# A change to a kernel

A Trainium2 kernel in Tile for eight cores. Each change is traced through the code before it is run; then its result is given, and at the end why.

## The inputs

From the reference program:

~~~python
kernel_name = 'mk_adj_ffn_d1_adj_r2_af4866'
~~~

The reference program's inputs, by name, type and shape, before any split over the cores:

~~~text
x: bfloat16 [4096, 128]
adj: bfloat16 [4096, 4096]
L0_gnn_h0: bfloat16 [4096, 128]
L0_gnn_a: bfloat16 [256, 1]
L0_gnn_temp: bfloat16 [5]
L0_ffn_gamma: bfloat16 [128]
L0_ffn_beta: bfloat16 [128]
L0_ffn_Wr: bfloat16 [128, 8]
L0_ffn_br: bfloat16 [8]
L0_ffn_W1: bfloat16 [8, 128, 256]
L0_ffn_b1: bfloat16 [8, 256]
L0_ffn_W2: bfloat16 [8, 256, 128]
L0_ffn_b2: bfloat16 [8, 128]
~~~

## The kernel

This version passes the check below.

~~~python
from concourse import mybir
F32 = mybir.dt.float32
BF = mybir.dt.bfloat16
ACTF = mybir.ActivationFunctionType
ALU = mybir.AluOpType
GROUPS = [list(range(8))]
EPS = 1e-5
THRESH = 1e-6
def input_shard_spec():
    rows = ("core_a", "core_b", "hbm")
    return {
        "x": (rows, None),
        "adj": (rows, None),
        "L0_gnn_h0": (rows, None),
    }
def gather(tc, every, mine):
    with tc.collective(replica_groups=GROUPS, shared_outs=[every], sems=1) as cc:
        inc = cc.remote_dma_broadcast_einops(every, mine, remote_sem=cc.sems[0], repeat="R p c -> S p R c")
        cc.wait_inc(cc.sems[0], inc, acquire=[every])
def kernel(tc, ins, outs):
    nc = tc.nc
    V, S, G, T = nc.vector, nc.scalar, nc.gpsimd, nc.tensor
    x_d, adj_d, h0_d = ins["x"], ins["adj"], ins["L0_gnn_h0"]
    out_d = outs[0]
    with tc.sbuf_pool(name="c", bufs=1) as cp, tc.sbuf_pool(name="w", bufs=2) as wp:
        x = cp.tile([128, 4, 128], BF, name="x")
        nc.sync.dma_start(out=x[:], in_=x_d[:, :].rearrange("(p t) f -> p t f", t=4))
        a2 = cp.tile([128, 2], BF, name="a2")
        S.dma_start(out=a2[:], in_=ins["L0_gnn_a"][:, :].rearrange("(k f) o -> f (k o)", k=2))
        adj = cp.tile([128, 8, 4, 512], BF, name="adj")
        adj_v = adj_d[:, :].rearrange("(p t) (r c) -> p t r c", t=4, r=8)
        for r in range(8):
            (nc.sync if r % 2 == 0 else S).dma_start(out=adj[:, r], in_=adj_v[:, :, r, :])
        temp = cp.tile([128, 5], BF, name="temp")
        nc.sync.dma_start(out=temp[:], in_=ins["L0_gnn_temp"][:].partition_broadcast(128))
        h0 = cp.tile([128, 4, 128], BF, name="h0")
        nc.sync.dma_start(out=h0[:], in_=h0_d[:, :].rearrange("(p t) f -> p t f", t=4))
        w1 = cp.tile([128, 8, 256], BF, name="w1")
        nc.sync.dma_start(out=w1[:], in_=ins["L0_ffn_W1"][:, :, :].rearrange("e d h -> d e h"))
        w2 = cp.tile([128, 8, 2, 128], BF, name="w2")
        nc.sync.dma_start(out=w2[:], in_=ins["L0_ffn_W2"][:, :, :].rearrange("e (p k) d -> p e k d", k=2))
        b1 = cp.tile([128, 8, 2], BF, name="b1")
        nc.sync.dma_start(out=b1[:], in_=ins["L0_ffn_b1"][:, :].rearrange("e (p k) -> p e k", k=2))
        b2 = cp.tile([128, 8, 128], BF, name="b2")
        G.memset(b2[:], 0.0)
        nc.sync.dma_start(out=b2[0:1], in_=ins["L0_ffn_b2"][:, :].unsqueeze(0))
        gb = cp.tile([128, 2], BF, name="gb")
        nc.sync.dma_start(out=gb[:, 0:1], in_=ins["L0_ffn_gamma"][:].unsqueeze(1))
        nc.sync.dma_start(out=gb[:, 1:2], in_=ins["L0_ffn_beta"][:].unsqueeze(1))
        wr = cp.tile([128, 8], BF, name="wr")
        nc.sync.dma_start(out=wr[:], in_=ins["L0_ffn_Wr"][:, :])
        br = cp.tile([128, 8], BF, name="br")
        nc.sync.dma_start(out=br[:], in_=ins["L0_ffn_br"][:].partition_broadcast(128))
        idf = cp.tile([128, 128], F32, name="idf")
        idb = cp.tile([128, 128], BF, name="idb")
        G.memset(idf[:], 0.0)
        G.affine_select(out=idf[:], in_=idf[:], compare_op=ALU.not_equal, fill=1.0, base=0,
                        pattern=[[-1, 128]], channel_multiplier=1)
        G.tensor_copy(idb[:], idf[:])
        one0 = cp.tile([128, 128], BF, name="one0")
        G.memset(one0[:], 0.0)
        G.memset(one0[0:1, :], 1.0)
        epst = cp.tile([128, 2], F32, name="epst")
        V.memset(epst[:, 0:1], EPS)
        V.memset(epst[:, 1:2], EPS * EPS)
        S.preload_act_table_set("natural_log_exp_and_others")
        def stats(src, name):
            st = wp.tile([128, 4, 6], F32, name=name + "s")
            mv = cp.tile([128, 4, 2], F32, name=name + "mv")
            for t in range(4):
                V.bn_stats(out=st[:, t], in_=src[:, t])
            for t in range(4):
                V.bn_aggr(out=mv[:, t], in_=st[:, t])
            return mv
        mv = stats(x, "ln1")
        rstd = cp.tile([128, 4], F32, name="rstd")
        S.activation(rstd[:], mv[:, :, 1], ACTF.Ln, bias=epst[:, 0:1])
        S.activation(rstd[:], rstd[:], ACTF.Exp, scale=-0.5)
        minef = cp.tile([128, 262], F32, name="minef")
        mine = minef[:].bitcast(BF)
        xl = mine[:, 0:516].rearrange("p (t c) -> p t c", t=4)
        for t in range(4):
            V.tensor_scalar(xl[:, t, 0:128], x[:, t], mv[:, t, 0:1], rstd[:, t:t + 1], ALU.subtract, ALU.mult)
        V.memset(xl[:, :, 128:129], 1.0)
        f2v = minef[:, 258:262]
        pT = cp.tile([128, 32, 512], BF, name="pT")
        everyf = cp.tile([128, 8, 262], F32, name="everyf")
        every = everyf[:].bitcast(BF)
        feat = cp.tile([128, 4, 128], F32, name="feat")
        featb = cp.tile([128, 512], BF, name="featb")
        every2 = cp.tile([128, 8, 512], BF, name="every2")
        base = cp.tile([128, 4, 128], F32, name="base")
        alpha = cp.tile([128, 4], F32, name="alpha")
        x2 = cp.tile([128, 4, 128], F32, name="x2")
        with tc.psum_pool(name="pacc", bufs=1) as pacc, tc.psum_pool(name="ptr", bufs=3) as ptr:
            with tc.psum_pool(name="pms", bufs=1) as pms:
                xlT = cp.tile([128, 512], BF, name="xlT")
                ps = pms.tile([128, 4, 128], BF, name="ps")
                for t in range(4):
                    T.transpose(ps[:, t], xl[:, t, 0:128], idb[:])
                V.tensor_copy(xlT[:], ps[:].rearrange("p t c -> p (t c)"))
                psf = pms.tile([128, 4], F32, name="ps")
                for t in range(4):
                    T.matmul(psf[:, t:t + 1], lhsT=xlT[:, t * 128:(t + 1) * 128], rhs=a2[:, 1:2], start=True, stop=True)
                V.tensor_copy(f2v, psf[:])
                R = cp.tile([128, 512], BF, name="R")
                psr = pms.tile([128, 512], F32, name="ps")
                T.matmul(psr[:], lhsT=a2[:, 0:1].to_broadcast([128, 128]), rhs=xlT[:], start=True, stop=True)
                S.activation(R[:], psr[:], ACTF.Exp, scale=0.8)
            gather(tc, everyf[:], minef[:])
            ev1 = every[:, :, 0:516].rearrange("p r (t c) -> p r t c", t=4)
            f2a = everyf[:, :, 258:262]
            B1 = cp.tile([128, 8, 4], F32, name="B1")
            B2 = cp.tile([128, 8, 4], F32, name="B2")
            S.activation(B1[:], f2a, ACTF.Exp)
            S.activation(B2[:], f2a, ACTF.Exp, scale=0.2)
            coe = cp.tile([128, 5], F32, name="coe")
            S.activation(coe[:], temp[:], ACTF.Exp, scale=-1.0)
            V.tensor_scalar(coe[:], coe[:], 1.0, None, ALU.add)
            V.reciprocal(coe[:], coe[:])
            acc = [pacc.tile([128, 512], F32, name=f"acc{t}") for t in range(4)]
            def front(g):
                r, h = g // 2, g % 2
                pt = ptr.tile([128, 2, 512], BF, name="pt")
                av = adj[:, r].rearrange("p t (q m) -> p t q m", m=4)
                for k in range(2):
                    for t in range(4):
                        T.transpose(pt[:, k, t * 128:(t + 1) * 128], av[:, t, :, 2 * h + k], idb[:])
                tmp = wp.tile([128, 2, 512], BF, name="tmp", bufs=3)
                for k in range(2):
                    m = 2 * h + k
                    V.tensor_scalar(tmp[:, k], R[:], B1[:, r, m:m + 1], B2[:, r, m:m + 1], ALU.mult, ALU.max)
                j = 4 * r + 2 * h
                V.tensor_tensor(pT[:, j:j + 2], tmp[:], pt[:], ALU.mult)
            def back(g):
                for k in range(2):
                    j = 2 * g + k
                    r, m = j // 4, j % 4
                    for t in range(4):
                        w = pT[:, j, t * 128:(t + 1) * 128]
                        T.matmul(acc[t][:, 0:129], lhsT=w, rhs=ev1[:, r, m], start=(j == 0), stop=(j == 31),
                                 skip_group_check=True)
                        T.matmul(acc[t][:, 256:384], lhsT=w, rhs=w, start=False, stop=(j == 31),
                                 skip_group_check=True)
            for g in range(18):
                if g < 16:
                    front(g)
                if g >= 2:
                    back(g - 2)
            rl = cp.tile([128, 4], F32, name="rl")
            rs = cp.tile([128, 4], F32, name="rs")
            for t in range(4):
                V.reciprocal(rl[:, t:t + 1], acc[t][:, 128:129])
                dj = wp.tile([128, 128], F32, name="dj")
                V.scalar_tensor_tensor(dj[:], acc[t][:, 256:384], 0.5, idf[:], ALU.mult, ALU.mult,
                                       accum_out=rs[:, t:t + 1])
            V.tensor_tensor(rs[:], rs[:], rl[:], ALU.mult)
            V.tensor_tensor(rs[:], rs[:], rl[:], ALU.mult)
            cc_ = cp.tile([128, 4], F32, name="cc_")
            om = cp.tile([128, 5], F32, name="om")
            V.tensor_scalar(om[:], coe[:], -1.0, 1.0, ALU.mult, ALU.add)
            V.tensor_scalar(cc_[:], rs[:], -1.0, om[:, 2:3], ALU.mult, ALU.add)
            vt = cp.tile([128, 4, 128], F32, name="vt")
            for t in range(4):
                V.tensor_scalar(vt[:, t], xl[:, t, 0:128], cc_[:, t:t + 1], None, ALU.mult)
            for t in range(4):
                V.scalar_tensor_tensor(vt[:, t], acc[t][:, 0:128], rl[:, t:t + 1], vt[:, t], ALU.mult, ALU.add)
            V.tensor_scalar(feat[:], vt[:], THRESH, -THRESH, ALU.min, ALU.max)
            V.tensor_tensor(featb[:], vt[:].rearrange("p t c -> p (t c)"), feat[:].rearrange("p t c -> p (t c)"),
                            ALU.subtract)
            gather(tc, every2[:], featb[:])
            V.tensor_tensor(feat[:], vt[:], feat[:], ALU.subtract)
            kk = cp.tile([128, 4], F32, name="kk")
            c01 = cp.tile([128, 2], F32, name="c01")
            V.tensor_tensor(c01[:, 0:1], om[:, 1:2], coe[:, 0:1], ALU.mult)
            V.tensor_tensor(c01[:, 1:2], om[:, 1:2], om[:, 0:1], ALU.mult)
            V.tensor_scalar(kk[:], rs[:], coe[:, 1:2], c01[:, 0:1], ALU.mult, ALU.add)
            V.tensor_scalar(alpha[:], kk[:], coe[:, 3:4], None, ALU.mult)
            V.tensor_scalar(alpha[:], alpha[:], -1.0, coe[:, 1:2], ALU.mult, ALU.add)
            V.tensor_tensor(alpha[:], alpha[:], rl[:], ALU.mult)
            V.scalar_tensor_tensor(base[:], h0[:], c01[:, 1:2], x[:], ALU.mult, ALU.add)
            for t in range(4):
                V.scalar_tensor_tensor(base[:, t], feat[:, t], kk[:, t:t + 1], base[:, t], ALU.mult, ALU.add)
            ev2 = every2[:].rearrange("p r (t c) -> p r t c", t=4)
            for t in range(4):
                for j in range(32):
                    T.matmul(acc[t][:, 0:128], lhsT=pT[:, j, t * 128:(t + 1) * 128], rhs=ev2[:, j // 4, j % 4],
                             start=(j == 0), stop=(j == 31))
                V.scalar_tensor_tensor(x2[:, t], acc[t][:, 0:128], alpha[:, t:t + 1], base[:, t], ALU.mult, ALU.add)
        mv2 = stats(x2, "ln2")
        rstd2 = cp.tile([128, 4], F32, name="rstd2")
        S.activation(rstd2[:], mv2[:, :, 1], ACTF.Ln, scale=1.0 + EPS, bias=epst[:, 1:2])
        S.activation(rstd2[:], rstd2[:], ACTF.Exp, scale=-0.5)
        S.preload_act_table_set("gelu_and_others")
        gbf = cp.tile([128, 2], F32, name="gbf")
        V.tensor_copy(gbf[:], gb[:])
        wrf = cp.tile([128, 8], F32, name="wrf")
        V.tensor_copy(wrf[:], wr[:])
        xc = cp.tile([128, 4, 128], F32, name="xc")
        xnf = cp.tile([128, 512], F32, name="xnf")
        xnb = cp.tile([128, 512], BF, name="xnb")
        ww = cp.tile([128, 4, 8], F32, name="ww")
        y = cp.tile([128, 4, 128], F32, name="y")
        outb = cp.tile([128, 512], BF, name="outb")
        allo = cp.tile([128, 8, 512], BF, name="allo")
        with tc.psum_pool(name="px", bufs=1) as px, tc.psum_pool(name="ph", bufs=3) as ph, \
                tc.psum_pool(name="py", bufs=2) as py:
            pxt = px.tile([128, 4, 128], F32, name="pxt")
            for t in range(4):
                V.tensor_scalar(xc[:, t], x2[:, t], mv2[:, t, 0:1], rstd2[:, t:t + 1], ALU.subtract, ALU.mult)
                T.transpose(pxt[:, t], xc[:, t], idf[:])
            pf = pxt[:].rearrange("p t c -> p (t c)")
            S.activation(xnb[:], pf, ACTF.Identity, scale=gbf[:, 0:1], bias=gbf[:, 1:2])
            V.tensor_scalar(xnf[:], pf, gbf[:, 0:1], gbf[:, 1:2], ALU.mult, ALU.add)
            plg = px.tile([128, 4, 8], F32, name="plg")
            for t in range(4):
                T.matmul(plg[:, t], lhsT=xnf[:, t * 128:(t + 1) * 128], rhs=wrf[:], start=True, stop=True)
            lg = cp.tile([128, 4, 8], F32, name="lg")
            V.tensor_tensor(lg[:], plg[:], br[:].unsqueeze(1).to_broadcast([128, 4, 8]), ALU.add)
            m8 = cp.tile([128, 4, 8], F32, name="m8")
            for t in range(4):
                V.max(out=m8[:, t], in_=lg[:, t])
            dd = cp.tile([128, 4], F32, name="dd")
            V.tensor_tensor(dd[:], m8[:, :, 0], m8[:, :, 1], ALU.subtract)
            S.activation(dd[:], dd[:], ACTF.Tanh, scale=0.5)
            wa = cp.tile([128, 4], F32, name="wa")
            wb = cp.tile([128, 4], F32, name="wb")
            V.tensor_scalar(wa[:], dd[:], 0.5, 0.5, ALU.mult, ALU.add)
            V.tensor_scalar(wb[:], dd[:], -0.5, 0.5, ALU.mult, ALU.add)
            w2t = cp.tile([128, 4, 8], F32, name="w2t")
            for t in range(4):
                V.tensor_scalar(ww[:, t], lg[:, t], m8[:, t, 0:1], wa[:, t:t + 1], ALU.is_equal, ALU.mult)
                V.tensor_scalar(w2t[:, t], lg[:, t], m8[:, t, 1:2], wb[:, t:t + 1], ALU.is_equal, ALU.mult)
            V.tensor_tensor(ww[:], ww[:], w2t[:], ALU.add)
            for e in range(8):
                hT = []
                for k in range(2):
                    p = ph.tile([128, 512], F32, name="p")
                    wv = w1[:, e].rearrange("d (q m) -> d q m", m=2)[:, :, k]
                    T.matmul(p[:], lhsT=wv, rhs=xnb[:], start=True, stop=True)
                    h = wp.tile([128, 512], BF, name=f"h{k}")
                    S.activation(h[:], p[:], ACTF.Gelu, bias=b1[:, e, k:k + 1])
                    hT.append(h)
                yp = py.tile([128, 4, 128], F32, name="yp")
                T.matmul(yp[:], lhsT=one0[:], rhs=b2[:, e].unsqueeze(1).to_broadcast([128, 4, 128]),
                         start=True, stop=False, skip_group_check=True)
                for t in range(4):
                    for k in range(2):
                        T.matmul(yp[:, t], lhsT=hT[k][:, t * 128:(t + 1) * 128], rhs=w2[:, e, k],
                                 start=False, stop=(k == 1), skip_group_check=True)
                for t in range(4):
                    prev = x2[:, t] if e == 0 else y[:, t]
                    dst = outb[:, t * 128:(t + 1) * 128] if e == 7 else y[:, t]
                    V.scalar_tensor_tensor(dst, yp[:, t], ww[:, t, e:e + 1], prev, ALU.mult, ALU.add)
        gather(tc, allo[:], outb[:])
        nc.sync.dma_start(out=out_d[:, :].rearrange("(r p t) f -> p r (t f)", r=8, t=4), in_=allo[:])
~~~

## The check

Each version is built for the chip and then run in the instruction-level simulator with its race detector on. The run must end, and the outputs must be finite and agree with the reference within bounds. A version can fail by a data race, a semaphore race, a deadlock, NaN or inf, wrong values, a read of memory that it has not written, or a refusal by the build. The simulator fills memory that was never written with NaN and refuses most reads of bytes that still belong to an earlier tile. Tile gives a tile its slot at its first write; tiles of one tag take their slots in the order in which the code first writes them, while other ready work may be reordered; a deadlock over slots is found when the kernel is built.

## Change 1, to the kernel above

~~~diff
--- before.py
+++ after.py
@@ -6,6 +6,8 @@
 GROUPS = [list(range(8))]
 EPS = 1e-5
 THRESH = 1e-6
+NPRE = 3
+EARLY = 3
 def input_shard_spec():
     rows = ("core_a", "core_b", "hbm")
     return {
@@ -13,244 +15,370 @@
         "adj": (rows, None),
         "L0_gnn_h0": (rows, None),
     }
-def gather(tc, every, mine):
+class Pinned:
+    def __init__(self, tc, eng):
+        self._tc, self._eng = tc, eng
+    def __getattr__(self, name):
+        fn = getattr(self._eng, name)
+        def call(*a, **k):
+            ins = fn(*a, **k)
+            self._tc.keep_in_program_order(ins)
+            return ins
+        return call
+def gather(tc, every, mine, after_send=None):
     with tc.collective(replica_groups=GROUPS, shared_outs=[every], sems=1) as cc:
         inc = cc.remote_dma_broadcast_einops(every, mine, remote_sem=cc.sems[0], repeat="R p c -> S p R c")
+        if after_send is not None:
+            after_send()
         cc.wait_inc(cc.sems[0], inc, acquire=[every])
 def kernel(tc, ins, outs):
     nc = tc.nc
-    V, S, G, T = nc.vector, nc.scalar, nc.gpsimd, nc.tensor
+    G = nc.gpsimd
+    V, S, T, SP = (Pinned(tc, e) for e in (nc.vector, nc.scalar, nc.tensor, nc.sync))
     x_d, adj_d, h0_d = ins["x"], ins["adj"], ins["L0_gnn_h0"]
     out_d = outs[0]
-    with tc.sbuf_pool(name="c", bufs=1) as cp, tc.sbuf_pool(name="w", bufs=2) as wp:
+    with tc.sbuf_pool(name="c", bufs=1) as cp, tc.sbuf_pool(name="w", bufs=2) as wp, \
+            tc.psum_pool(name="ps", bufs=1) as pp:
         x = cp.tile([128, 4, 128], BF, name="x")
-        nc.sync.dma_start(out=x[:], in_=x_d[:, :].rearrange("(p t) f -> p t f", t=4))
+        SP.dma_start(out=x[:], in_=x_d[:, :].rearrange("(p t) f -> p t f", t=4))
+        adj = cp.tile([128, 8, 4, 512], BF, name="adj")
+        adj_v = adj_d[:, :].rearrange("(p t) (r c) -> p t r c", t=4, r=8)
+        for r in range(NPRE):
+            SP.dma_start(out=adj[:, r], in_=adj_v[:, :, r, :])
         a2 = cp.tile([128, 2], BF, name="a2")
         S.dma_start(out=a2[:], in_=ins["L0_gnn_a"][:, :].rearrange("(k f) o -> f (k o)", k=2))
-        adj = cp.tile([128, 8, 4, 512], BF, name="adj")
-        adj_v = adj_d[:, :].rearrange("(p t) (r c) -> p t r c", t=4, r=8)
-        for r in range(8):
-            (nc.sync if r % 2 == 0 else S).dma_start(out=adj[:, r], in_=adj_v[:, :, r, :])
         temp = cp.tile([128, 5], BF, name="temp")
-        nc.sync.dma_start(out=temp[:], in_=ins["L0_gnn_temp"][:].partition_broadcast(128))
-        h0 = cp.tile([128, 4, 128], BF, name="h0")
-        nc.sync.dma_start(out=h0[:], in_=h0_d[:, :].rearrange("(p t) f -> p t f", t=4))
-        w1 = cp.tile([128, 8, 256], BF, name="w1")
-        nc.sync.dma_start(out=w1[:], in_=ins["L0_ffn_W1"][:, :, :].rearrange("e d h -> d e h"))
-        w2 = cp.tile([128, 8, 2, 128], BF, name="w2")
-        nc.sync.dma_start(out=w2[:], in_=ins["L0_ffn_W2"][:, :, :].rearrange("e (p k) d -> p e k d", k=2))
-        b1 = cp.tile([128, 8, 2], BF, name="b1")
-        nc.sync.dma_start(out=b1[:], in_=ins["L0_ffn_b1"][:, :].rearrange("e (p k) -> p e k", k=2))
-        b2 = cp.tile([128, 8, 128], BF, name="b2")
-        G.memset(b2[:], 0.0)
-        nc.sync.dma_start(out=b2[0:1], in_=ins["L0_ffn_b2"][:, :].unsqueeze(0))
-        gb = cp.tile([128, 2], BF, name="gb")
-        nc.sync.dma_start(out=gb[:, 0:1], in_=ins["L0_ffn_gamma"][:].unsqueeze(1))
-        nc.sync.dma_start(out=gb[:, 1:2], in_=ins["L0_ffn_beta"][:].unsqueeze(1))
-        wr = cp.tile([128, 8], BF, name="wr")
-        nc.sync.dma_start(out=wr[:], in_=ins["L0_ffn_Wr"][:, :])
-        br = cp.tile([128, 8], BF, name="br")
-        nc.sync.dma_start(out=br[:], in_=ins["L0_ffn_br"][:].partition_broadcast(128))
+        S.dma_start(out=temp[:], in_=ins["L0_gnn_temp"][:].partition_broadcast(128))
+        S.preload_act_table_set("exp_and_others")
         idf = cp.tile([128, 128], F32, name="idf")
         idb = cp.tile([128, 128], BF, name="idb")
-        G.memset(idf[:], 0.0)
+        ones = cp.tile([128, 128], BF, name="ones")
+        b2 = cp.tile([128, 128], BF, name="b2")
+        wwp = cp.tile([128, 4, 128], BF, name="wwp")
+        V.memset(idb[:], 0.0)
+        G.affine_select(out=idb[:], in_=idb[:], compare_op=ALU.not_equal, fill=1.0, base=0,
+                        pattern=[[-1, 128]], channel_multiplier=1)
+        V.memset(ones[:], 1.0)
+        V.memset(idf[:], 0.0)
         G.affine_select(out=idf[:], in_=idf[:], compare_op=ALU.not_equal, fill=1.0, base=0,
                         pattern=[[-1, 128]], channel_multiplier=1)
-        G.tensor_copy(idb[:], idf[:])
-        one0 = cp.tile([128, 128], BF, name="one0")
-        G.memset(one0[:], 0.0)
-        G.memset(one0[0:1, :], 1.0)
-        epst = cp.tile([128, 2], F32, name="epst")
-        V.memset(epst[:, 0:1], EPS)
-        V.memset(epst[:, 1:2], EPS * EPS)
-        S.preload_act_table_set("natural_log_exp_and_others")
-        def stats(src, name):
-            st = wp.tile([128, 4, 6], F32, name=name + "s")
-            mv = cp.tile([128, 4, 2], F32, name=name + "mv")
-            for t in range(4):
-                V.bn_stats(out=st[:, t], in_=src[:, t])
-            for t in range(4):
-                V.bn_aggr(out=mv[:, t], in_=st[:, t])
-            return mv
-        mv = stats(x, "ln1")
+        V.memset(b2[:], 0.0)
+        V.memset(wwp[:], 0.0)
+        minef = cp.tile([128, 264], F32, name="minef")
+        mine = minef[:].bitcast(BF)
+        mine_x = mine[:, 0:516].rearrange("p (t c) -> p t c", t=4)
+        everyf = cp.tile([128, 8, 264], F32, name="everyf")
+        every = everyf[:].bitcast(BF)
+        ev1 = every[:, :, 0:516].rearrange("p r (t c) -> p r t c", t=4)
+        evq = every[:, :, 516:520]
+        evC = everyf[:, :, 260:264]
+        pT = cp.tile([128, 32, 512], BF, name="pT")
+        pts = {}
+        def flip(g):
+            r, h = g // 2, g % 2
+            pt = pp.tile([128, 2, 512], BF, name="pt", bufs=3)
+            av = adj[:, r].rearrange("p t (q m) -> p t q m", m=4)
+            for k in range(2):
+                for t in range(4):
+                    T.transpose(pt[:, k, t * 128:(t + 1) * 128], av[:, t, :, 2 * h + k], idb[:])
+            pts[g] = pt
+        def stash(g):
+            S.activation(pT[:, 2 * g:2 * g + 2], pts[g][:], ACTF.Copy)
+            pts[g] = None
+        xT = cp.tile([128, 512], BF, name="xT")
+        psx = pp.tile([128, 4, 128], BF, name="ms")
+        for t in range(4):
+            T.transpose(psx[:, t], x[:, t], idb[:])
+        S.activation(xT[:], psx[:].rearrange("p t c -> p (t c)"), ACTF.Copy)
+        st = cp.tile([128, 4, 6], F32, name="st")
+        mv = cp.tile([128, 4, 2], F32, name="mv")
+        for t in range(4):
+            V.bn_stats(out=st[:, t], in_=x[:, t])
+        for t in range(4):
+            V.bn_aggr(out=mv[:, t], in_=st[:, t])
         rstd = cp.tile([128, 4], F32, name="rstd")
-        S.activation(rstd[:], mv[:, :, 1], ACTF.Ln, bias=epst[:, 0:1])
-        S.activation(rstd[:], rstd[:], ACTF.Exp, scale=-0.5)
-        minef = cp.tile([128, 262], F32, name="minef")
-        mine = minef[:].bitcast(BF)
-        xl = mine[:, 0:516].rearrange("p (t c) -> p t c", t=4)
-        for t in range(4):
-            V.tensor_scalar(xl[:, t, 0:128], x[:, t], mv[:, t, 0:1], rstd[:, t:t + 1], ALU.subtract, ALU.mult)
-        V.memset(xl[:, :, 128:129], 1.0)
-        f2v = minef[:, 258:262]
-        pT = cp.tile([128, 32, 512], BF, name="pT")
-        everyf = cp.tile([128, 8, 262], F32, name="everyf")
-        every = everyf[:].bitcast(BF)
+        G.tensor_scalar(rstd[:], mv[:, :, 1], EPS, -0.5, ALU.add, ALU.pow)
+        psf = pp.tile([128, 5, 2], F32, name="ms")
+        T.matmul(psf[:, 4], lhsT=ones[:], rhs=a2[:], start=True, stop=True)
+        for t in range(4):
+            T.matmul(psf[:, t], lhsT=xT[:, t * 128:(t + 1) * 128], rhs=a2[:], start=True, stop=True)
+        flip(0)
+        flip(1)
+        stash(0)
+        stash(1)
+        sa = cp.tile([128, 2], F32, name="sa")
+        fn = cp.tile([128, 2, 4], F32, name="fn")
+        V.tensor_copy(sa[:], psf[:, 4])
+        for k in (1, 0):
+            V.scalar_tensor_tensor(fn[:, k], mv[:, :, 0], sa[:, k:k + 1], psf[:, 0:4, k], ALU.mult, ALU.subtract)
+        V.tensor_tensor(fn[:], fn[:], rstd[:].unsqueeze(1).to_broadcast([128, 2, 4]), ALU.mult)
+        B2 = cp.tile([128, 4], F32, name="B2")
+        S.activation(B2[:], fn[:, 1], ACTF.Exp, scale=-0.2)
+        S.activation(minef[:, 260:264], fn[:, 1], ACTF.Exp, scale=-0.8)
+        S.activation(mine[:, 516:520], fn[:, 1], ACTF.Exp, scale=-0.4)
+        sc = cp.tile([128, 4], F32, name="sc")
+        V.tensor_tensor(sc[:], rstd[:], B2[:], ALU.mult)
+        V.tensor_copy(mine_x[:, :, 128], B2[:])
+        for t in range(4):
+            V.tensor_scalar(mine_x[:, t, 0:128], x[:, t], mv[:, t, 0:1], sc[:, t:t + 1], ALU.subtract, ALU.mult)
+        def release():
+            G.memset(adj[:, NPRE, 0, 0:2], 0.0)
+        gather(tc, everyf[:], minef[:], release)
+        for r in range(NPRE, 8):
+            SP.dma_start(out=adj[:, r], in_=adj_v[:, :, r, :])
+        h0 = cp.tile([128, 4, 128], BF, name="h0")
+        SP.dma_start(out=h0[:], in_=h0_d[:, :].rearrange("(p t) f -> p t f", t=4))
+        w1 = cp.tile([128, 8, 256], BF, name="w1")
+        SP.dma_start(out=w1[:], in_=ins["L0_ffn_W1"][:, :, :].rearrange("e d h -> d e h"))
+        w2 = cp.tile([128, 8, 2, 128], BF, name="w2")
+        SP.dma_start(out=w2[:], in_=ins["L0_ffn_W2"][:, :, :].rearrange("e (p k) d -> p e k d", k=2))
+        b1 = cp.tile([128, 8, 2], BF, name="b1")
+        SP.dma_start(out=b1[:], in_=ins["L0_ffn_b1"][:, :].rearrange("e (p k) -> p e k", k=2))
+        SP.dma_start(out=b2[0:8], in_=ins["L0_ffn_b2"][:, :])
+        gb = cp.tile([128, 2], BF, name="gb")
+        SP.dma_start(out=gb[:, 0:1], in_=ins["L0_ffn_gamma"][:].unsqueeze(1))
+        SP.dma_start(out=gb[:, 1:2], in_=ins["L0_ffn_beta"][:].unsqueeze(1))
+        wr = cp.tile([128, 8], BF, name="wr")
+        SP.dma_start(out=wr[:], in_=ins["L0_ffn_Wr"][:, :])
+        br = cp.tile([128, 8], BF, name="br")
+        SP.dma_start(out=br[:], in_=ins["L0_ffn_br"][:].partition_broadcast(128))
+        flip(2)
+        stash(2)
+        psr = pp.tile([128, 512], F32, name="ms")
+        for t in range(4):
+            T.matmul(psr[:, t * 128:(t + 1) * 128], lhsT=fn[:, 0, t:t + 1].to_broadcast([128, 128]), rhs=idf[:],
+                     start=True, stop=True)
+        R = cp.tile([128, 512], BF, name="R")
+        S.activation(R[:], psr[:], ACTF.Exp, scale=-0.8)
+        S.preload_act_table_set("gelu_and_others")
+        for g in range(3, 2 * NPRE):
+            flip(g)
+            stash(g)
+        coe = cp.tile([128, 5], F32, name="coe")
+        om = cp.tile([128, 5], F32, name="om")
+        S.activation(coe[:], temp[:], ACTF.Tanh, scale=0.5)
+        V.tensor_scalar(om[:], coe[:], -0.5, 0.5, ALU.mult, ALU.add)
+        V.tensor_scalar(coe[:], coe[:], 0.5, 0.5, ALU.mult, ALU.add)
+        c01 = cp.tile([128, 2], F32, name="c01")
+        V.tensor_tensor(c01[:, 0:1], om[:, 1:2], coe[:, 0:1], ALU.mult)
+        V.tensor_tensor(c01[:, 1:2], om[:, 1:2], om[:, 0:1], ALU.mult)
+        xl = cp.tile([128, 4, 128], F32, name="xl")
+        for t in range(4):
+            V.tensor_scalar(xl[:, t], x[:, t], mv[:, t, 0:1], rstd[:, t:t + 1], ALU.subtract, ALU.mult)
+        acc = [pp.tile([128, 2, 512], F32, name=f"acc{h}") for h in range(2)]
+        sqs = {}
+        def weigh(g):
+            r, h = g // 2, g % 2
+            tmp = wp.tile([128, 2, 512], BF, name="tmp", bufs=3)
+            for k in range(2):
+                V.tensor_scalar(tmp[:, k], R[:], evC[:, r, 2 * h + k:2 * h + k + 1], 1.0, ALU.mult, ALU.max)
+            dst = pT[:, 2 * g:2 * g + 2]
+            V.tensor_tensor(dst, tmp[:], dst if pts[g] is None else pts[g][:], ALU.mult)
+            sq = wp.tile([128, 2, 512], BF, name="sq", bufs=3)
+            S.activation(sq[:], dst, ACTF.Square)
+            sqs[g] = sq
+        def prop(g, t):
+            for k in range(2):
+                j = 2 * g + k
+                T.matmul(acc[t // 2][:, t % 2, 0:129], lhsT=pT[:, j, t * 128:(t + 1) * 128], rhs=ev1[:, j // 4, j % 4],
+                         start=(j == 0), stop=(j == 31), skip_group_check=True)
+        def squares(g, t):
+            for k in range(2):
+                j = 2 * g + k
+                T.matmul(acc[t // 2][:, t % 2, 129:130], lhsT=sqs[g][:, k, t * 128:(t + 1) * 128],
+                         rhs=evq[:, j // 4, j % 4:j % 4 + 1], start=False, stop=(j == 31), skip_group_check=True)
+        for g in range(16):
+            if 2 * NPRE <= g + 2 < 16:
+                flip(g + 2)
+            weigh(g)
+            if g >= 1:
+                for t in range(4):
+                    prop(g - 1, t)
+            if g >= 2:
+                for t in range(4):
+                    squares(g - 2, t)
+        for t in range(4):
+            prop(15, t)
+        for t in range(4):
+            squares(14, t)
+            squares(15, t)
+        rl = cp.tile([128, 4], F32, name="rl")
+        rs = cp.tile([128, 4], F32, name="rs")
+        ncc = cp.tile([128, 4], F32, name="ncc")
+        u = cp.tile([128, 4, 128], F32, name="u")
+        vt = cp.tile([128, 4, 128], F32, name="vt")
         feat = cp.tile([128, 4, 128], F32, name="feat")
-        featb = cp.tile([128, 512], BF, name="featb")
-        every2 = cp.tile([128, 8, 512], BF, name="every2")
+        featb = [cp.tile([128, 256], BF, name=f"featb{h}") for h in range(2)]
+        every2 = [cp.tile([128, 8, 256], BF, name=f"every2{h}") for h in range(2)]
+        for h in range(2):
+            s = slice(2 * h, 2 * h + 2)
+            V.reciprocal(rl[:, s], acc[h][:, :, 128])
+            for t in (2 * h, 2 * h + 1):
+                S.activation(u[:, t], acc[h][:, t % 2, 0:128], ACTF.Copy, scale=rl[:, t:t + 1])
+            V.scalar_tensor_tensor(rs[:, s], acc[h][:, :, 129], 0.5, rl[:, s], ALU.mult, ALU.mult)
+            V.tensor_tensor(rs[:, s], rs[:, s], rl[:, s], ALU.mult)
+            V.tensor_scalar(ncc[:, s], rs[:, s], om[:, 2:3], None, ALU.subtract)
+            for t in (2 * h, 2 * h + 1):
+                V.scalar_tensor_tensor(vt[:, t], xl[:, t], ncc[:, t:t + 1], u[:, t], ALU.mult, ALU.subtract)
+            V.tensor_scalar(feat[:, s], vt[:, s], THRESH, -THRESH, ALU.min, ALU.max)
+            V.tensor_tensor(feat[:, s], feat[:, s], vt[:, s], ALU.subtract)
+            for t in (2 * h, 2 * h + 1):
+                S.activation(featb[h][:, (t % 2) * 128:(t % 2) * 128 + 128], feat[:, t], ACTF.Copy,
+                             scale=B2[:, t:t + 1])
+            gather(tc, every2[h][:], featb[h][:])
+        kk = cp.tile([128, 4], F32, name="kk")
         base = cp.tile([128, 4, 128], F32, name="base")
         alpha = cp.tile([128, 4], F32, name="alpha")
         x2 = cp.tile([128, 4, 128], F32, name="x2")
-        with tc.psum_pool(name="pacc", bufs=1) as pacc, tc.psum_pool(name="ptr", bufs=3) as ptr:
-            with tc.psum_pool(name="pms", bufs=1) as pms:
-                xlT = cp.tile([128, 512], BF, name="xlT")
-                ps = pms.tile([128, 4, 128], BF, name="ps")
-                for t in range(4):
-                    T.transpose(ps[:, t], xl[:, t, 0:128], idb[:])
-                V.tensor_copy(xlT[:], ps[:].rearrange("p t c -> p (t c)"))
-                psf = pms.tile([128, 4], F32, name="ps")
-                for t in range(4):
-                    T.matmul(psf[:, t:t + 1], lhsT=xlT[:, t * 128:(t + 1) * 128], rhs=a2[:, 1:2], start=True, stop=True)
-                V.tensor_copy(f2v, psf[:])
-                R = cp.tile([128, 512], BF, name="R")
-                psr = pms.tile([128, 512], F32, name="ps")
-                T.matmul(psr[:], lhsT=a2[:, 0:1].to_broadcast([128, 128]), rhs=xlT[:], start=True, stop=True)
-                S.activation(R[:], psr[:], ACTF.Exp, scale=0.8)
-            gather(tc, everyf[:], minef[:])
-            ev1 = every[:, :, 0:516].rearrange("p r (t c) -> p r t c", t=4)
-            f2a = everyf[:, :, 258:262]
-            B1 = cp.tile([128, 8, 4], F32, name="B1")
-            B2 = cp.tile([128, 8, 4], F32, name="B2")
-            S.activation(B1[:], f2a, ACTF.Exp)
-            S.activation(B2[:], f2a, ACTF.Exp, scale=0.2)
-            coe = cp.tile([128, 5], F32, name="coe")
-            S.activation(coe[:], temp[:], ACTF.Exp, scale=-1.0)
-            V.tensor_scalar(coe[:], coe[:], 1.0, None, ALU.add)
-            V.reciprocal(coe[:], coe[:])
-            acc = [pacc.tile([128, 512], F32, name=f"acc{t}") for t in range(4)]
-            def front(g):
-                r, h = g // 2, g % 2
-                pt = ptr.tile([128, 2, 512], BF, name="pt")
-                av = adj[:, r].rearrange("p t (q m) -> p t q m", m=4)
-                for k in range(2):
-                    for t in range(4):
-                        T.transpose(pt[:, k, t * 128:(t + 1) * 128], av[:, t, :, 2 * h + k], idb[:])
-                tmp = wp.tile([128, 2, 512], BF, name="tmp", bufs=3)
-                for k in range(2):
-                    m = 2 * h + k
-                    V.tensor_scalar(tmp[:, k], R[:], B1[:, r, m:m + 1], B2[:, r, m:m + 1], ALU.mult, ALU.max)
-                j = 4 * r + 2 * h
-                V.tensor_tensor(pT[:, j:j + 2], tmp[:], pt[:], ALU.mult)
-            def back(g):
-                for k in range(2):
-                    j = 2 * g + k
-                    r, m = j // 4, j % 4
-                    for t in range(4):
-                        w = pT[:, j, t * 128:(t + 1) * 128]
-                        T.matmul(acc[t][:, 0:129], lhsT=w, rhs=ev1[:, r, m], start=(j == 0), stop=(j == 31),
-                                 skip_group_check=True)
-                        T.matmul(acc[t][:, 256:384], lhsT=w, rhs=w, start=False, stop=(j == 31),
-                                 skip_group_check=True)
-            for g in range(18):
-                if g < 16:
-                    front(g)
-                if g >= 2:
-                    back(g - 2)
-            rl = cp.tile([128, 4], F32, name="rl")
-            rs = cp.tile([128, 4], F32, name="rs")
-            for t in range(4):
-                V.reciprocal(rl[:, t:t + 1], acc[t][:, 128:129])
-                dj = wp.tile([128, 128], F32, name="dj")
-                V.scalar_tensor_tensor(dj[:], acc[t][:, 256:384], 0.5, idf[:], ALU.mult, ALU.mult,
-                                       accum_out=rs[:, t:t + 1])
-            V.tensor_tensor(rs[:], rs[:], rl[:], ALU.mult)
-            V.tensor_tensor(rs[:], rs[:], rl[:], ALU.mult)
-            cc_ = cp.tile([128, 4], F32, name="cc_")
-            om = cp.tile([128, 5], F32, name="om")
-            V.tensor_scalar(om[:], coe[:], -1.0, 1.0, ALU.mult, ALU.add)
-            V.tensor_scalar(cc_[:], rs[:], -1.0, om[:, 2:3], ALU.mult, ALU.add)
-            vt = cp.tile([128, 4, 128], F32, name="vt")
-            for t in range(4):
-                V.tensor_scalar(vt[:, t], xl[:, t, 0:128], cc_[:, t:t + 1], None, ALU.mult)
-            for t in range(4):
-                V.scalar_tensor_tensor(vt[:, t], acc[t][:, 0:128], rl[:, t:t + 1], vt[:, t], ALU.mult, ALU.add)
-            V.tensor_scalar(feat[:], vt[:], THRESH, -THRESH, ALU.min, ALU.max)
-            V.tensor_tensor(featb[:], vt[:].rearrange("p t c -> p (t c)"), feat[:].rearrange("p t c -> p (t c)"),
-                            ALU.subtract)
-            gather(tc, every2[:], featb[:])
-            V.tensor_tensor(feat[:], vt[:], feat[:], ALU.subtract)
-            kk = cp.tile([128, 4], F32, name="kk")
-            c01 = cp.tile([128, 2], F32, name="c01")
-            V.tensor_tensor(c01[:, 0:1], om[:, 1:2], coe[:, 0:1], ALU.mult)
-            V.tensor_tensor(c01[:, 1:2], om[:, 1:2], om[:, 0:1], ALU.mult)
-            V.tensor_scalar(kk[:], rs[:], coe[:, 1:2], c01[:, 0:1], ALU.mult, ALU.add)
-            V.tensor_scalar(alpha[:], kk[:], coe[:, 3:4], None, ALU.mult)
-            V.tensor_scalar(alpha[:], alpha[:], -1.0, coe[:, 1:2], ALU.mult, ALU.add)
-            V.tensor_tensor(alpha[:], alpha[:], rl[:], ALU.mult)
-            V.scalar_tensor_tensor(base[:], h0[:], c01[:, 1:2], x[:], ALU.mult, ALU.add)
-            for t in range(4):
-                V.scalar_tensor_tensor(base[:, t], feat[:, t], kk[:, t:t + 1], base[:, t], ALU.mult, ALU.add)
-            ev2 = every2[:].rearrange("p r (t c) -> p r t c", t=4)
-            for t in range(4):
-                for j in range(32):
-                    T.matmul(acc[t][:, 0:128], lhsT=pT[:, j, t * 128:(t + 1) * 128], rhs=ev2[:, j // 4, j % 4],
-                             start=(j == 0), stop=(j == 31))
-                V.scalar_tensor_tensor(x2[:, t], acc[t][:, 0:128], alpha[:, t:t + 1], base[:, t], ALU.mult, ALU.add)
-        mv2 = stats(x2, "ln2")
-        rstd2 = cp.tile([128, 4], F32, name="rstd2")
-        S.activation(rstd2[:], mv2[:, :, 1], ACTF.Ln, scale=1.0 + EPS, bias=epst[:, 1:2])
-        S.activation(rstd2[:], rstd2[:], ACTF.Exp, scale=-0.5)
-        S.preload_act_table_set("gelu_and_others")
+        V.tensor_scalar(kk[:], rs[:], coe[:, 1:2], c01[:, 0:1], ALU.mult, ALU.add)
+        V.tensor_scalar(alpha[:], kk[:], coe[:, 3:4], None, ALU.mult)
+        V.tensor_scalar(alpha[:], alpha[:], -1.0, coe[:, 1:2], ALU.mult, ALU.add)
+        V.tensor_tensor(alpha[:], alpha[:], rl[:], ALU.mult)
+        V.scalar_tensor_tensor(base[:], h0[:], c01[:, 1:2], x[:], ALU.mult, ALU.add)
+        for t in range(4):
+            V.scalar_tensor_tensor(base[:, t], feat[:, t], kk[:, t:t + 1], base[:, t], ALU.mult, ALU.add)
         gbf = cp.tile([128, 2], F32, name="gbf")
-        V.tensor_copy(gbf[:], gb[:])
+        V.tensor_scalar(gbf[:, 0:1], gb[:, 0:1], (1.0 + EPS) ** -0.5, None, ALU.mult)
+        V.tensor_copy(gbf[:, 1:2], gb[:, 1:2])
         wrf = cp.tile([128, 8], F32, name="wrf")
         V.tensor_copy(wrf[:], wr[:])
+        acc2 = [pp.tile([128, 2, 512], F32, name=f"acc{h}") for h in range(2)]
+        def prop2(t, hj):
+            for r in range(8):
+                for m in (0, 1):
+                    j = 4 * r + 2 * hj + m
+                    T.matmul(acc2[t // 2][:, t % 2, 0:128], lhsT=pT[:, j, t * 128:(t + 1) * 128],
+                             rhs=every2[hj][:, r, m * 128:(m + 1) * 128],
+                             start=(hj == 0 and r == 0 and m == 0), stop=(hj == 1 and r == 7 and m == 1))
         xc = cp.tile([128, 4, 128], F32, name="xc")
         xnf = cp.tile([128, 512], F32, name="xnf")
         xnb = cp.tile([128, 512], BF, name="xnb")
         ww = cp.tile([128, 4, 8], F32, name="ww")
         y = cp.tile([128, 4, 128], F32, name="y")
-        outb = cp.tile([128, 512], BF, name="outb")
-        allo = cp.tile([128, 8, 512], BF, name="allo")
-        with tc.psum_pool(name="px", bufs=1) as px, tc.psum_pool(name="ph", bufs=3) as ph, \
-                tc.psum_pool(name="py", bufs=2) as py:
-            pxt = px.tile([128, 4, 128], F32, name="pxt")
-            for t in range(4):
+        outb = [cp.tile([128, 256], BF, name=f"outb{h}") for h in range(2)]
+        allo = [cp.tile([128, 8, 256], BF, name=f"allo{h}") for h in range(2)]
+        st2 = cp.tile([128, 4, 6], F32, name="st2")
+        mv2 = cp.tile([128, 4, 2], F32, name="mv2")
+        rstd2 = cp.tile([128, 4], F32, name="rstd2")
+        lg = cp.tile([128, 4, 8], F32, name="lg")
+        m8 = cp.tile([128, 4, 8], F32, name="m8")
+        dd = cp.tile([128, 4], F32, name="dd")
+        wa = cp.tile([128, 4], F32, name="wa")
+        wb = cp.tile([128, 4], F32, name="wb")
+        w2t = cp.tile([128, 4, 8], F32, name="w2t")
+        wwT = cp.tile([128, 512], BF, name="wwT")
+        def norm(h):
+            s = slice(2 * h, 2 * h + 2)
+            for t in (2 * h, 2 * h + 1):
+                V.scalar_tensor_tensor(x2[:, t], acc2[h][:, t % 2, 0:128], alpha[:, t:t + 1], base[:, t],
+                                       ALU.mult, ALU.subtract if False else ALU.add)
+                V.bn_stats(out=st2[:, t], in_=x2[:, t])
+                V.bn_aggr(out=mv2[:, t], in_=st2[:, t])
+            G.tensor_scalar(rstd2[:, s], mv2[:, s, 1], EPS * EPS / (1.0 + EPS), -0.5, ALU.add, ALU.pow)
+            for t in (2 * h, 2 * h + 1):
                 V.tensor_scalar(xc[:, t], x2[:, t], mv2[:, t, 0:1], rstd2[:, t:t + 1], ALU.subtract, ALU.mult)
-                T.transpose(pxt[:, t], xc[:, t], idf[:])
-            pf = pxt[:].rearrange("p t c -> p (t c)")
-            S.activation(xnb[:], pf, ACTF.Identity, scale=gbf[:, 0:1], bias=gbf[:, 1:2])
-            V.tensor_scalar(xnf[:], pf, gbf[:, 0:1], gbf[:, 1:2], ALU.mult, ALU.add)
-            plg = px.tile([128, 4, 8], F32, name="plg")
-            for t in range(4):
-                T.matmul(plg[:, t], lhsT=xnf[:, t * 128:(t + 1) * 128], rhs=wrf[:], start=True, stop=True)
-            lg = cp.tile([128, 4, 8], F32, name="lg")
-            V.tensor_tensor(lg[:], plg[:], br[:].unsqueeze(1).to_broadcast([128, 4, 8]), ALU.add)
-            m8 = cp.tile([128, 4, 8], F32, name="m8")
-            for t in range(4):
+        def turn(h):
+            pxt = pp.tile([128, 256], F32, name="ms")
+            for t in (2 * h, 2 * h + 1):
+                T.transpose(pxt[:, (t % 2) * 128:(t % 2) * 128 + 128], xc[:, t], idf[:])
+            c = slice(256 * h, 256 * h + 256)
+            S.activation(xnb[:, c], pxt[:], ACTF.Identity, scale=gbf[:, 0:1], bias=gbf[:, 1:2])
+            V.tensor_scalar(xnf[:, c], pxt[:], gbf[:, 0:1], gbf[:, 1:2], ALU.mult, ALU.add)
+        def route_mm(h):
+            plg = pp.tile([128, 2, 8], F32, name="ms")
+            for t in (2 * h, 2 * h + 1):
+                T.matmul(plg[:, t % 2], lhsT=xnf[:, t * 128:(t + 1) * 128], rhs=wrf[:], start=True, stop=True)
+            return plg
+        def route(h, plg):
+            s = slice(2 * h, 2 * h + 2)
+            V.tensor_tensor(lg[:, s], plg[:], br[:].unsqueeze(1).to_broadcast([128, 2, 8]), ALU.add)
+            for t in (2 * h, 2 * h + 1):
                 V.max(out=m8[:, t], in_=lg[:, t])
-            dd = cp.tile([128, 4], F32, name="dd")
-            V.tensor_tensor(dd[:], m8[:, :, 0], m8[:, :, 1], ALU.subtract)
-            S.activation(dd[:], dd[:], ACTF.Tanh, scale=0.5)
-            wa = cp.tile([128, 4], F32, name="wa")
-            wb = cp.tile([128, 4], F32, name="wb")
-            V.tensor_scalar(wa[:], dd[:], 0.5, 0.5, ALU.mult, ALU.add)
-            V.tensor_scalar(wb[:], dd[:], -0.5, 0.5, ALU.mult, ALU.add)
-            w2t = cp.tile([128, 4, 8], F32, name="w2t")
-            for t in range(4):
+            V.tensor_tensor(dd[:, s], m8[:, s, 0], m8[:, s, 1], ALU.subtract)
+            S.activation(dd[:, s], dd[:, s], ACTF.Tanh, scale=0.5)
+            V.tensor_scalar(wa[:, s], dd[:, s], 0.5, 0.5, ALU.mult, ALU.add)
+            V.tensor_scalar(wb[:, s], dd[:, s], -0.5, 0.5, ALU.mult, ALU.add)
+            for t in (2 * h, 2 * h + 1):
                 V.tensor_scalar(ww[:, t], lg[:, t], m8[:, t, 0:1], wa[:, t:t + 1], ALU.is_equal, ALU.mult)
                 V.tensor_scalar(w2t[:, t], lg[:, t], m8[:, t, 1:2], wb[:, t:t + 1], ALU.is_equal, ALU.mult)
-            V.tensor_tensor(ww[:], ww[:], w2t[:], ALU.add)
-            for e in range(8):
-                hT = []
+            V.tensor_tensor(ww[:, s], ww[:, s], w2t[:, s], ALU.add)
+            V.tensor_copy(wwp[:, s, 0:8], ww[:, s])
+        def bias2(h):
+            c = slice(256 * h, 256 * h + 256)
+            pw = pp.tile([128, 256], BF, name="ms")
+            for t in (2 * h, 2 * h + 1):
+                T.transpose(pw[:, (t % 2) * 128:(t % 2) * 128 + 128], wwp[:, t], idb[:])
+            V.tensor_copy(wwT[:, c], pw[:])
+            pb = pp.tile([128, 2, 128], F32, name="ms")
+            for t in (2 * h, 2 * h + 1):
+                T.matmul(pb[:, t % 2], lhsT=wwT[:, t * 128:(t + 1) * 128], rhs=b2[:], start=True, stop=True)
+            V.tensor_tensor(x2[:, 2 * h:2 * h + 2], x2[:, 2 * h:2 * h + 2], pb[:], ALU.add)
+        units = [(e, 0, 2) for e in range(EARLY)] + [(e, 2, 4) for e in range(EARLY)] + \
+                [(e, 0, 4) for e in range(EARLY, 8)]
+        hs, yps = {}, {}
+        def mm1(i):
+            e, ta, tb = units[i]
+            n = 128 * (tb - ta)
+            hs[i] = []
+            for k in range(2):
+                p = pp.tile([128, 512], F32, name="pt", bufs=3)
+                wv = w1[:, e].rearrange("d (q m) -> d q m", m=2)[:, :, k]
+                T.matmul(p[:, 0:n], lhsT=wv, rhs=xnb[:, 128 * ta:128 * tb], start=True, stop=True)
+                h = wp.tile([128, 512], BF, name=f"h{k}", bufs=3)
+                S.activation(h[:, 0:n], p[:, 0:n], ACTF.Gelu, bias=b1[:, e, k:k + 1])
+                hs[i].append(h)
+        def mm2(i):
+            e, ta, tb = units[i]
+            if i % 2 == 0:
+                yps[i // 2] = pp.tile([128, 2, 4, 128], F32, name=f"acc{0 if i == 0 else (i // 2 + 1) % 2}")
+            yp = yps[i // 2][:, i % 2]
+            for t in range(ta, tb):
                 for k in range(2):
-                    p = ph.tile([128, 512], F32, name="p")
-                    wv = w1[:, e].rearrange("d (q m) -> d q m", m=2)[:, :, k]
-                    T.matmul(p[:], lhsT=wv, rhs=xnb[:], start=True, stop=True)
-                    h = wp.tile([128, 512], BF, name=f"h{k}")
-                    S.activation(h[:], p[:], ACTF.Gelu, bias=b1[:, e, k:k + 1])
-                    hT.append(h)
-                yp = py.tile([128, 4, 128], F32, name="yp")
-                T.matmul(yp[:], lhsT=one0[:], rhs=b2[:, e].unsqueeze(1).to_broadcast([128, 4, 128]),
-                         start=True, stop=False, skip_group_check=True)
-                for t in range(4):
-                    for k in range(2):
-                        T.matmul(yp[:, t], lhsT=hT[k][:, t * 128:(t + 1) * 128], rhs=w2[:, e, k],
-                                 start=False, stop=(k == 1), skip_group_check=True)
-                for t in range(4):
-                    prev = x2[:, t] if e == 0 else y[:, t]
-                    dst = outb[:, t * 128:(t + 1) * 128] if e == 7 else y[:, t]
-                    V.scalar_tensor_tensor(dst, yp[:, t], ww[:, t, e:e + 1], prev, ALU.mult, ALU.add)
-        gather(tc, allo[:], outb[:])
-        nc.sync.dma_start(out=out_d[:, :].rearrange("(r p t) f -> p r (t f)", r=8, t=4), in_=allo[:])
+                    T.matmul(yp[:, t], lhsT=hs[i][k][:, (t - ta) * 128:(t - ta + 1) * 128], rhs=w2[:, e, k],
+                             start=(k == 0), stop=(k == 1))
+        def add(i):
+            e, ta, tb = units[i]
+            yp = yps[i // 2][:, i % 2]
+            for t in range(ta, tb):
+                prev = x2[:, t] if e == 0 else y[:, t]
+                dst = outb[t // 2][:, (t % 2) * 128:(t % 2) * 128 + 128] if e == 7 else y[:, t]
+                V.scalar_tensor_tensor(dst, yp[:, t], ww[:, t, e:e + 1], prev, ALU.mult, ALU.add)
+        for t in (0, 1):
+            prop2(t, 0)
+        for t in (0, 1):
+            prop2(t, 1)
+        norm(0)
+        for t in (2, 3):
+            prop2(t, 0)
+        turn(0)
+        plg0 = route_mm(0)
+        mm1(0)
+        prop2(2, 1)
+        mm1(1)
+        prop2(3, 1)
+        route(0, plg0)
+        bias2(0)
+        mm2(0)
+        norm(1)
+        mm1(2)
+        mm2(1)
+        turn(1)
+        plg1 = route_mm(1)
+        mm1(3)
+        add(0)
+        add(1)
+        route(1, plg1)
+        mm2(2)
+        bias2(1)
+        add(2)
+        for i in range(4, len(units) + 1):
+            if i < len(units):
+                mm1(i)
+            if i >= 4:
+                mm2(i - 1)
+                add(i - 1)
+        out_v = out_d[:, :].rearrange("(r p t) f -> p r (t f)", r=8, t=4)
+        for h in range(2):
+            gather(tc, allo[h][:], outb[h][:])
+        for h in range(2):
+            SP.dma_start(out=out_v[:, :, 256 * h:256 * h + 256], in_=allo[h][:])
~~~

### Trace

1. Hunks in order.
- `NPRE = 3`, `EARLY = 3` and `class Pinned`: V, S, T and SP keep program order; G does not. `gather` gains `after_send`.
- Loads: adj slabs 0..2 go early on SP; slabs 3..7 and the weights follow the first gather.
- PSUM: one pool `pp` with tags `pt` (3), `ms` (1), `acc0` and `acc1` (1 each).
- First half: f1 and f2 are rebuilt as the negated `fn`; the payload is `minef` [128,264]; `rstd` comes from pow on G; transposes are stashed into `pT`; sums of squares use `Square` and column 129.
- Second gather is split into halves; `prop2`, `norm`, `turn`, `route` and `bias2` work by half; the expert loop runs over 11 `units`; the output gather is split too.

2. Is there PSUM space? `pt` is [128,2,512] BF = 2 KiB, or [128,512] F32 = 2 KiB: three banks. `ms` is at most 2 KiB: one bank. `acc0` and `acc1` are 4 KiB each ([128,2,4,128] F32 is also 4 KiB): four banks. That is 3+1+4 = 8, exactly the banks of a partition. SBUF has large margin: adj and pT take 32 KiB each and each other tile is far smaller.

3. Is every payload byte written before the send? `mine_x` covers bf16 0..515: `mine_x[:, t, 0:128]` for four t and `mine_x[:, :, 128]`. `mine[:, 516:520]` is fp32 words 258 and 259. `minef[:, 260:264]` covers the remainder. All 264 words are written, and `evq` and `evC` read matching ranges.

4. Does the algebra hold? `fn[:, k] = mean*sa_k - x.a_k`, times rstd, so fn = -f. `psf[:, 4]` is ones-transposed times a2, the column sum on every partition. `B2` = exp(0.2 f2), `evC` = exp(0.8 f2), `evq` = exp(0.4 f2). The old weight max(R e^f2, e^0.2f2) equals B2*max(R*evC, 1). B2 sits in the values, in the denominator column 128 and in `featb`. The squared weight needs B2 squared = exp(0.4 f2), which is `evq`. For `psr`, out[m,n] = sum over k of fn[k]*idf[k,n] = fn[n], and `scale=-0.8` gives exp(0.8 f1). Signs agree.

5. Could the column-129 sums lose or inherit bits? Iteration g=1 runs `prop(0, t)`: j=0 with start=True clears the bank's bits and writes columns 0..128; j=1 accumulates. At g=2 `prop(1, t)` precedes `squares(0, t)`, whose first write to column 129 has start=False with a clear bit, so it overwrites. j=1 then adds. A middle trip, g=8, runs prop(7) and squares(6), accumulating. The tail runs prop(15), squares(14), squares(15). No second start falls in those banks: each t has its own, `acc[t // 2][:, t % 2]`. This is the rule the Trainium skill's PSUM page gives for two groups in a bank, first_mm only on the first matmul there.

6. Can the early slots deadlock? `ms` order is psx, psf, psr. psf waits for S's copy into xT; psr waits for V's two `fn` reads, which need only mv and sa. S then runs stash(0) and stash(1), whose transposes T issues before psr. For `pt`, flips 0..5 are freed by stashes. In the loop flip(6), flip(7) and flip(8) come at g=4, 5 and 6; flip(9) at g=7 needs weigh(6), which V issued an iteration earlier and which needs no later T work. sq(g) needs squares(g-3), issued on T at g-1. No cycle.

7. Is the thresholded feature right? `ncc = rs - om2` is minus the old cc_, so vt = xl*ncc - u is the negated vt. Then feat = clamp(-v) + v = v - clamp(v), the old feat. `om` is computed from tanh before `coe` is overwritten; 0.5-0.5*tanh is 1-sigmoid. u, rs and rl each read the acc half only after every T instruction for it.

8. Are the split gathers indexed right? `featb[h]` holds t=2h and 2h+1. prop2 uses j = 4r+2hj+m with `every2[hj][:, r, m*128...]`, so t index 2hj+m matches j%4. Start occurs only at hj=0, r=0, m=0, stop at hj=1, r=7, m=1; each t has its own bank, so groups left open between halves do not clear one another.

9. Does the pinned order of the second half cycle? T runs prop2(0,1), prop2(2..3, 0), turn(0), route_mm(0), mm1(0), prop2(2,1), mm1(1), prop2(3,1), bias2(0), mm2(0), mm1(2), mm2(1), turn(1). `plg0` takes `ms` after S and V read `pxt`; both reads precede anything dependent on plg0. pw waits for V's read of plg0 and the wwp copy, which needs S's Tanh behind the four gelus of mm1(0) and mm1(1). Those need only earlier T work. The fourth `p` needs the first gelu, which is issued. pb waits for V's copy of pw; pxt(1) for V's x2 add. The order closes.

10. acc tags by hand: i=0 gives acc0 (acc2[0] read in norm(0)); i=2 gives (1+1)%2 = acc0, waiting for add(0) and add(1), which V issues before route(1). i=4 gives acc1, after norm(1) read acc2[1]; i=6 acc0, i=8 acc1, i=10 acc0. Each needs only adds already issued. In the loop, i=4 does mm1(4), mm2(3), add(3); i=11 does mm2(10), add(10). Eleven units, none skipped. h slots: mm1(3) needs mm2(0), mm1(4) needs mm2(1), mm1(5) needs mm2(2); all precede.

11. Does the unit order add each expert once per t? t=0,1 take e=0,1,2 from units 0..2; t=2,3 from units 3..5; units 6..10 are e=3..7 for all t. e=0 reads x2 after `bias2` of that half: add(0) follows bias2(0), add(3) follows bias2(1). e=7 writes both outb halves.

12. Bias and norm: wwp is zeroed, columns 0:8 filled, so wwT rows past 7 are zero, and b2 rows past 7 are zero by the memset before the DMA. The sum of ww_e*b2_e matches the removed `one0` term. For LN2, ((1+EPS)var+EPS²)^-0.5 is (1+EPS)^-0.5 times the new pow, and that factor is in `gbf[:, 0:1]`, used by both xnb and xnf.

13. Legal operands? G's compute instructions touch only SBUF (mv, mv2, rstd, rstd2, idb, idf, adj). Each V instruction has at most one PSUM input. The fp32 psr matmul has both operands fp32; bf16 transposes write bf16 PSUM at unit step. ALU.pow on G is not described by the Trainium skill; nothing printed contradicts it.

14. `release` writes `adj[:, NPRE, 0, 0:2]`, then SP's DMA overwrites those bytes. Could the zero land last? The write-after-write is on a tile, so Tile orders the memset before slab 3's DMA, and flip(6) reads after the DMA. How the collective treats an extra G instruction between send and wait is not printed.

15. Weighing: no fault was found. The riskiest new access is column 129 with start=False, closed by `prop(g - 1, t)` preceding `squares(g - 2, t)` on the pinned T queue. Residual risk lies in pow on G, pinning against the collectives, and router rounding. The forecast is a pass.

Verdict before the run: it passes the check (chance of passing: 80 in 100).

### Result

The version was refused by the build.

~~~text
AssertionError: tensor_scalar on nc.gpsimd: op0=add and op1=pow must each be one of bypass, add, subtract, mult, max, min, is_equal, is_gt, is_ge, is_le, is_lt, the Pool engine's TENSOR_SCALAR op set (neuron-cc: NCC_IXCG966 "Instruction engine check failed (Pool)"; a bit-vector op pair is a Vector-engine-only form there, NCC_IBIR766). not_equal and the bit-vector ops run on nc.vector.tensor_scalar; divide, pow, mod and abs_max on neither engine's tensor_scalar
~~~

## Trying a fix

The build refuses a Pool `tensor_scalar` whose pair is op0=add, op1=pow; both must come from its listed set. Change 1 set this off with `G.tensor_scalar(rstd[:], ..., EPS, -0.5, ALU.add, ALU.pow)`, and the same slip stands in `norm`: `G.tensor_scalar(rstd2[:, s], ...)`. The message also denies pow to the Vector engine's tensor_scalar, so moving either line to V cures nothing. A repair must supply (var + c)^-0.5 from other operations. ScalarE can: Ln with c as bias, then Exp with scale -0.5, as the passing kernel did. Constants EPS and EPS*EPS/(1+EPS) can sit in a bias tile. Both functions share `natural_log_exp_and_others`; `norm` returns to the gelu set afterwards, because gelus precede norm(1) and follow both norms.

~~~diff
--- before.py
+++ after.py
@@ -50,5 +50,8 @@
         temp = cp.tile([128, 5], BF, name="temp")
         S.dma_start(out=temp[:], in_=ins["L0_gnn_temp"][:].partition_broadcast(128))
-        S.preload_act_table_set("exp_and_others")
+        S.preload_act_table_set("natural_log_exp_and_others")
+        epst = cp.tile([128, 2], F32, name="epst")
+        V.memset(epst[:, 0:1], EPS)
+        V.memset(epst[:, 1:2], EPS * EPS / (1.0 + EPS))
         idf = cp.tile([128, 128], F32, name="idf")
         idb = cp.tile([128, 128], BF, name="idb")
@@ -98,5 +101,6 @@
             V.bn_aggr(out=mv[:, t], in_=st[:, t])
         rstd = cp.tile([128, 4], F32, name="rstd")
-        G.tensor_scalar(rstd[:], mv[:, :, 1], EPS, -0.5, ALU.add, ALU.pow)
+        S.activation(rstd[:], mv[:, :, 1], ACTF.Ln, bias=epst[:, 0:1])
+        S.activation(rstd[:], rstd[:], ACTF.Exp, scale=-0.5)
         psf = pp.tile([128, 5, 2], F32, name="ms")
         T.matmul(psf[:, 4], lhsT=ones[:], rhs=a2[:], start=True, stop=True)
@@ -275,5 +279,8 @@
                 V.bn_stats(out=st2[:, t], in_=x2[:, t])
                 V.bn_aggr(out=mv2[:, t], in_=st2[:, t])
-            G.tensor_scalar(rstd2[:, s], mv2[:, s, 1], EPS * EPS / (1.0 + EPS), -0.5, ALU.add, ALU.pow)
+            S.preload_act_table_set("natural_log_exp_and_others")
+            S.activation(rstd2[:, s], mv2[:, s, 1], ACTF.Ln, bias=epst[:, 1:2])
+            S.activation(rstd2[:, s], rstd2[:, s], ACTF.Exp, scale=-0.5)
+            S.preload_act_table_set("gelu_and_others")
             for t in (2 * h, 2 * h + 1):
                 V.tensor_scalar(xc[:, t], x2[:, t], mv2[:, t, 0:1], rstd2[:, t:t + 1], ALU.subtract, ALU.mult)
~~~

No pow remains, and exp(-0.5 ln(var + c)) equals the refused expression, so `gbf` keeps its factor. The new S instructions wait only for V's variance, which depends on work earlier in program order, so no cycle arises; PSUM stays at eight banks and `epst` adds 32 bytes per partition. The refusal came early in the build, so later lines are untested: pinning around preloads and collectives, the `release` memset and the split gathers may hide a second fault. Chance of passing: 66 in 100.

The patched version passed the check.

The run confirms that the patched version builds and passes; it was not run on a chip. The patch cures the fault. It gives up pow on Pool: S's pinned queue now carries both norms' Ln and Exp, with four set changes in `norm`. The forecast says the new instructions "wait only for V's variance"; each Ln also needs V's `epst` memset. "The refusal came early in the build" is a guess: the message gives no position.

## Why change 1 failed

The deciding rule comes from the message: a Pool `tensor_scalar` takes each of its two ops from a fixed set, and pow is outside it. What protected these lines before the change was the kernel's own route to the inverse root, Ln and Exp on S, which asked no `tensor_scalar` for a power. Which of the two added lines stopped the build is not printed.

On a chip. The build refuses this version, so no program exists and nothing reaches a chip.

The trace in hindsight. Step 13 went wrong. It checked that G touches only SBUF, then said "nothing printed contradicts it" of pow on G and so closed a legality question on the absence of a rule. Step 15 kept pow on G as a residual risk but still forecast a pass.

What the printed code showed is a warning, not the rule: the earlier kernel computed `rstd` and `rstd2` through `ACTF.Ln` and `ACTF.Exp` and used pow nowhere, so no printed line vouched for the new op pair. The message states the op set.

Step 12 checked the algebra of the new `rstd2` without asking whether the instruction exists; the patched version keeps that algebra and passes. Step 2's bank total of 8 and step 10's `acc` tags recount correctly.

To carry over. When a change puts an ALU op into a Pool tensor_scalar that the kernel has not used there, check both op0 and op1 against that instruction's op set: pow is refused in tensor_scalar on Pool and Vector alike, while Ln and Exp on ScalarE give the same power.
